# Shared-expert rows stored to their own DRAM tensor by the sync queue and summed into the final rows by accumulating DMAs

A Trainium2 kernel in raw Bass, reviewed for correctness before it was run.

## The reference

~~~python
import numpy as np
import jax
import jax.numpy as jnp
def _softmax(x, axis=-1):
    return jax.nn.softmax(x, axis=axis)
def _gelu(x):
    return jax.nn.gelu(x, approximate=True)
def _silu(x):
    return jax.nn.silu(x)
def _sigmoid(x):
    return jax.nn.sigmoid(x)
def _layernorm(x, axis=-1, eps=1e-05):
    m = jnp.mean(x, axis=axis, keepdims=True)
    v = jnp.var(x, axis=axis, keepdims=True)
    return (x - m) / jnp.sqrt(v + eps)
def _scatter_add(tgt, idx, src, axis=0):
    return tgt.at[idx].add(src)
def _segment_sum(src, seg, n):
    return jax.ops.segment_sum(src, seg, n)
kernel_name = 'mk_decoder_postln_d1_seqx_r4_336016'
def setup_inputs(seed: int=0):
    np.random.seed(seed)
    _w = jnp.asarray
    def _rec_inputs():
        import jax
        import jax.numpy as jnp
        _rk = jax.random.key(seed)
        x = 7.22e-05 + 1 * jax.random.normal(jax.random.fold_in(_rk, 1), (16, 256, 512), jnp.float32)
        _lenS = 256 - jax.random.randint(jax.random.fold_in(_rk, 7), (16,), 0, max(1, 256 // 4) + 1, jnp.int32)
        _lenS2 = 256 - jax.random.randint(jax.random.fold_in(_rk, 8), (16,), 0, max(1, 256 // 4) + 1, jnp.int32)
        _ctx_512P = jax.random.normal(jax.random.fold_in(_rk, 11), (16, 16, 128), jnp.float32)
        _ctx_512c = jax.random.dirichlet(jax.random.fold_in(_rk, 511), 0.3 * jnp.ones((16,), jnp.float32), (16, 256))
        _ctx_512t = jnp.einsum('bsk,bkd->bsd', _ctx_512c, _ctx_512P)
        _ctx_512t = _ctx_512t * jax.lax.rsqrt(jnp.mean(jnp.square(_ctx_512t)) + 1e-12) * 0.953939
        ctx_512 = -0.000514642 + 1.00011 * (_ctx_512t + 0.3 * jax.random.normal(jax.random.fold_in(_rk, 611), (16, 256, 128), jnp.float32))
        return (x, ctx_512)
    x, ctx_512 = _rec_inputs()
    def _L0_attn_setup():
        import jax, jax.numpy as jnp
        import numpy as np
        E = 512
        H = 3
        key = jax.random.key(seed)
        ks = jax.random.split(key, 6)
        B, N = (4, 512)
        x = jax.random.normal(ks[0], (B, N, E), dtype=jnp.float32)
        Wq = jax.random.normal(ks[1], (H, E, E), dtype=jnp.float32) * 0.02
        Wk = jax.random.normal(ks[2], (H, E, E), dtype=jnp.float32) * 0.02
        Wv = jax.random.normal(ks[3], (H, E, E), dtype=jnp.float32) * 0.02
        fc_w = jax.random.normal(ks[4], (E, E), dtype=jnp.float32) * 0.02
        fc_b = jax.random.normal(ks[5], (E,), dtype=jnp.float32) * 0.02
        return {'x': x, 'Wq': Wq, 'Wk': Wk, 'Wv': Wv, 'fc_w': fc_w, 'fc_b': fc_b}
    _L0_attn_all = _L0_attn_setup()
    _L0_attn_in = {k: v for k, v in _L0_attn_all.items() if k in ('Wq', 'Wk', 'Wv', 'fc_w', 'fc_b')}
    del _L0_attn_all
    def _L0_xattn_setup():
        import jax, jax.numpy as jnp
        import numpy as np
        B, S, H, NH, L = (2, 512, 512, 16, 128)
        HD = H // NH
        key = jax.random.key(seed)
        k1, k2, k3, k4, k5 = jax.random.split(key, 5)
        scale = 0.02
        return {'q': jax.random.normal(k1, (B, S, H), dtype=jnp.float32), 'latent_kv': jax.random.normal(k2, (B, S, L), dtype=jnp.float32), 'Wq': jax.random.normal(k3, (H, H), dtype=jnp.float32) * scale, 'Wkv_expand': jax.random.normal(k4, (2 * H, L), dtype=jnp.float32) * scale, 'Wout': jax.random.normal(k5, (H, H), dtype=jnp.float32) * scale}
    _L0_xattn_all = _L0_xattn_setup()
    _L0_xattn_in = {k: v for k, v in _L0_xattn_all.items() if k in ('Wq', 'Wkv_expand', 'Wout')}
    del _L0_xattn_all
    def _L0_ffn_setup():
        import jax, jax.numpy as jnp
        import numpy as np
        H = 512
        F = 352
        E = 64
        TOP_K = 6
        CAP = 128
        SCALE = 1.0
        F_SH = 2 * F
        B, S = (1, 512)
        key = jax.random.key(seed)
        ks = jax.random.split(key, 8)
        s = 0.02
        return {'hidden_states': jax.random.normal(ks[0], (B, S, H), jnp.float32), 'gate_w': jax.random.normal(ks[1], (E, H), jnp.float32) * s, 'w_gate': jax.random.normal(ks[2], (E, H, F), jnp.float32) * s, 'w_up': jax.random.normal(ks[3], (E, H, F), jnp.float32) * s, 'w_down': jax.random.normal(ks[4], (E, F, H), jnp.float32) * s, 'sh_gate': jax.random.normal(ks[5], (F_SH, H), jnp.float32) * s, 'sh_up': jax.random.normal(ks[6], (F_SH, H), jnp.float32) * s, 'sh_down': jax.random.normal(ks[7], (H, F_SH), jnp.float32) * s}
    _L0_ffn_all = _L0_ffn_setup()
    _L0_ffn_in = {k: v for k, v in _L0_ffn_all.items() if k in ('gate_w', 'w_gate', 'w_up', 'w_down', 'sh_gate', 'sh_up', 'sh_down')}
    del _L0_ffn_all
    return {'x': x, 'ctx_512': ctx_512, 'L0_attn_Wq': _L0_attn_in['Wq'], 'L0_attn_Wk': _L0_attn_in['Wk'], 'L0_attn_Wv': _L0_attn_in['Wv'], 'L0_attn_fc_w': _L0_attn_in['fc_w'], 'L0_attn_fc_b': _L0_attn_in['fc_b'], 'L0_xattn_Wq': _L0_xattn_in['Wq'], 'L0_xattn_Wkv_expand': _L0_xattn_in['Wkv_expand'], 'L0_xattn_Wout': _L0_xattn_in['Wout'], 'L0_ffn_gate_w': _L0_ffn_in['gate_w'], 'L0_ffn_w_gate': _L0_ffn_in['w_gate'], 'L0_ffn_w_up': _L0_ffn_in['w_up'], 'L0_ffn_w_down': _L0_ffn_in['w_down'], 'L0_ffn_sh_gate': _L0_ffn_in['sh_gate'], 'L0_ffn_sh_up': _L0_ffn_in['sh_up'], 'L0_ffn_sh_down': _L0_ffn_in['sh_down']}
def reference(x, ctx_512, L0_attn_Wq, L0_attn_Wk, L0_attn_Wv, L0_attn_fc_w, L0_attn_fc_b, L0_xattn_Wq, L0_xattn_Wkv_expand, L0_xattn_Wout, L0_ffn_gate_w, L0_ffn_w_gate, L0_ffn_w_up, L0_ffn_w_down, L0_ffn_sh_gate, L0_ffn_sh_up, L0_ffn_sh_down):
    import jax
    import jax.numpy as jnp
    def _L0_attn_ref(x, Wq, Wk, Wv, fc_w, fc_b):
        import jax, jax.numpy as jnp
        import numpy as np
        E = 512
        H = 3
        Q = jnp.einsum('bne,hde->hbnd', x, Wq)
        K = jnp.einsum('bne,hde->hbnd', x, Wk)
        V = jnp.einsum('bne,hde->hbnd', x, Wv)
        scale = 1.0 / jnp.sqrt(jnp.float32(E))
        scores = jnp.einsum('hbnd,hbmd->hbnm', Q, K) * scale
        w = jax.nn.softmax(scores, axis=2)
        attn = jnp.einsum('hbnm,hbmd->hbnd', w, V)
        mean = jnp.mean(attn, axis=0)
        return mean @ fc_w.T + fc_b
    def _L0_xattn_ref(q, latent_kv, Wq, Wkv_expand, Wout):
        import jax, jax.numpy as jnp
        import numpy as np
        B, S, H, NH, L = (2, 512, 512, 16, 128)
        HD = H // NH
        b, sq, _ = q.shape
        sk = latent_kv.shape[1]
        qp = q @ Wq.T
        kv = latent_kv @ Wkv_expand.T
        k, v = jnp.split(kv, 2, axis=-1)
        qh = qp.reshape(b, sq, NH, HD).transpose(0, 2, 1, 3)
        kh = k.reshape(b, sk, NH, HD).transpose(0, 2, 1, 3)
        vh = v.reshape(b, sk, NH, HD).transpose(0, 2, 1, 3)
        inv_sqrt_d = 1.0 / jnp.sqrt(jnp.float32(HD))
        scores = jnp.einsum('bhqd,bhkd->bhqk', qh, kh) * inv_sqrt_d
        causal = jnp.tril(jnp.ones((sq, sk), dtype=bool))
        scores = jnp.where(causal, scores, jnp.finfo(scores.dtype).min)
        attn = jax.nn.softmax(scores, axis=-1)
        out = jnp.einsum('bhqk,bhkd->bhqd', attn, vh)
        out = out.transpose(0, 2, 1, 3).reshape(b, sq, H)
        return out @ Wout.T
    def _L0_ffn_ref(hidden_states, gate_w, w_gate, w_up, w_down, sh_gate, sh_up, sh_down):
        import jax, jax.numpy as jnp
        import numpy as np
        H = 512
        F = 352
        E = 64
        TOP_K = 6
        CAP = 128
        SCALE = 1.0
        F_SH = 2 * F
        B, S = (1, 512)
        b, s, _ = hidden_states.shape
        x = hidden_states.reshape(-1, H)
        T = x.shape[0]
        logits = x.astype(jnp.float32) @ gate_w.astype(jnp.float32).T
        scores = jax.nn.softmax(logits, axis=-1)
        topk_w, topk_idx = jax.lax.top_k(scores, TOP_K)
        topk_w = topk_w * SCALE
        eid = topk_idx.reshape(-1)
        x_exp = jnp.repeat(x, TOP_K, axis=0)
        order = jnp.argsort(eid)
        eid_s = eid[order]
        counts = jnp.bincount(eid, length=E)
        starts = jnp.cumsum(counts) - counts
        pos = jnp.arange(T * TOP_K) - starts[eid_s]
        valid = pos < CAP
        pos_c = jnp.where(valid, pos, CAP)
        buf = jnp.zeros((E, CAP + 1, H), x.dtype).at[eid_s, pos_c].set(x_exp[order])
        g = jax.nn.silu(jnp.einsum('ech,ehf->ecf', buf, w_gate))
        u = jnp.einsum('ech,ehf->ecf', buf, w_up)
        d = jnp.einsum('ecf,efh->ech', g * u, w_down)
        out_s = jnp.where(valid[:, None], d[eid_s, pos_c], 0.0)
        out_exp = jnp.zeros_like(out_s).at[order].set(out_s)
        y = jnp.einsum('tkh,tk->th', out_exp.reshape(T, TOP_K, H), topk_w)
        y = y.astype(x.dtype).reshape(b, s, H)
        gs = jax.nn.silu(hidden_states @ sh_gate.T)
        us = hidden_states @ sh_up.T
        y = y + gs * us @ sh_down.T
        return y
    x = _layernorm(x + _L0_attn_ref(x, L0_attn_Wq, L0_attn_Wk, L0_attn_Wv, L0_attn_fc_w, L0_attn_fc_b), axis=-1)
    x = _layernorm(x + _L0_xattn_ref(x, ctx_512, L0_xattn_Wq, L0_xattn_Wkv_expand, L0_xattn_Wout), axis=-1)
    x = _layernorm(x + _L0_ffn_ref(x, L0_ffn_gate_w, L0_ffn_w_gate, L0_ffn_w_up, L0_ffn_w_down, L0_ffn_sh_gate, L0_ffn_sh_up, L0_ffn_sh_down), axis=-1)
    return x
_drawn_inputs = setup_inputs
def setup_inputs(seed=0):
    import zlib
    import numpy as np
    out = dict(_drawn_inputs(seed))
    spreads = {}
    factors = {'L0_attn_Wq': 8.0,
     'L0_attn_Wk': 8.0,
     'L0_attn_Wv': 7.444,
     'L0_attn_fc_w': 7.383,
     'L0_attn_fc_b': 2.756,
     'L0_xattn_Wq': 8.0,
     'L0_ffn_gate_w': 8.0,
     'L0_ffn_w_gate': 8.0,
     'L0_ffn_w_up': 8.0,
     'L0_ffn_w_down': 8.0}
    for name, (base, spread) in spreads.items():
        noise = np.random.default_rng([zlib.crc32(name.encode()), seed]).standard_normal(out[name].shape)
        drawn = base * np.exp(spread * noise) if base else spread * noise
        out[name] = jnp.asarray(drawn.astype(out[name].dtype))
    for name, factor in factors.items():
        out[name] = (out[name] * factor).astype(out[name].dtype)
    return out
~~~

## The kernel before

This version passed the check below.

Parts that the change does not touch are left out, as marked.

~~~python
import math
from contextlib import ExitStack
from dataclasses import dataclass
import concourse.bass as bass
from concourse import mybir
F32 = mybir.dt.float32
F16 = mybir.dt.float16
U32 = mybir.dt.uint32
ALU = mybir.AluOpType
ACT = mybir.ActivationFunctionType
AX = mybir.AxisListType
P = 128
B, N, E = 16, 256, 512
T = B * N
H = 3
NH, HD, L = 16, 32, 128
NX, F, TOPK, CAP = 64, 352, 6, 128
FS = 2 * F
EC = E // P
NB = N // P
FC = 3
F_START = [0, P, F - P]
SC6 = 6
S_START = [0, P, 2 * P, 3 * P, 4 * P, FS - P]
EPS = 1e-5
W_SCALE = 64.0
SLOTS = NX * CAP
DUMMY = T
NO_SLOT = 16384.0
PASSES = [(0, 0), (0, 1), (1, 0)]
BIAS_LOW = 32
class Memory:
    def __init__(self, nc, stack):
        self.nc, self.stack = nc, stack
    def sb(self, name, shape, dt):
        return self.stack.enter_context(self.nc.sbuf_tensor(name, shape, dt))
    def ps(self, name, shape, dt):
        return self.stack.enter_context(self.nc.psum_tensor(name, shape, dt))
    def sem(self, name):
        return self.nc.alloc_semaphore(name)
# ... lines 41 to 51 left out
class Loads:
    def __init__(self, m, am, z_cols, weights, shared):
# ... lines 54 to 63 left out
        at += down
        self.stage = dict(SG=am[:, at:at + half], SU=z_cols[:, 16384 - half:16384], SD=z_cols[:, 13312:16384])
        self.expert_out = am[:, at:at + 2 * E].rearrange("p (s n) -> p s n", s=2)
        self.shared_out = am[:, at + 2 * E:at + 6 * E].rearrange("p (s n) -> p s n", s=4)
# ... lines 68 to 70 left out
        self.w_in = {(k, s): m.sem(f"{k}{s}_in") for k in sizes for s in range(3)}
        self.shared_in = {k: m.sem(f"{k}_in") for k in ("SG", "SU", "SD")}
        self.blocks_in = [m.sem(f"x2T_blocks_in{s}") for s in range(2)]
    def land(self, m):
# ... lines 75 to 82 left out
        self.rows = [self.tile(k, 1)[:, 0, :] for k in range(T // P)]
    def tile(self, first, count):
        part, at = self.parts[min(first // PART, 2)], first - PART * min(first // PART, 2)
        return part[:, at:at + count, :]
    def shared_down(self, sp, sdT):
        dst, edge = self.stage["SD"].rearrange("p (c n) -> p c n", c=SC6), (SC6 - 1) * P
        rest = FS - edge
        sp.dma_start(dst[:, 0:SC6 - 1, :], sdT[0:edge, :].rearrange("(c p) n -> p c n", p=P))\
          .then_inc(self.shared_in["SD"], 16)
        for p0 in (0, P - rest):
            sp.dma_start(dst[p0:p0 + rest, SC6 - 1, :], sdT[edge:FS, :]).then_inc(self.shared_in["SD"], 16)
    def shared_gate(self, sp):
        sp.dma_start(self.stage["SG"].rearrange("p (c n) -> p c n", c=EC),
# ... lines 96 to 106 left out
    def down(self, sp, e):
# ... lines 108 to 111 left out
        sp.dma_start(to[FC * P - F:P, FC - 1, :],
                     w_down[e:e + 1, (FC - 1) * P:F, :].rearrange("o p n -> p (o n)"))\
          .then_inc(self.w_in["WD", e % 3], 16)
    def blocks(self, sp, x2T_d, g):
        sp.dma_start(self.x2t[g % 2][:, :, :, :, :].rearrange("p b a c n -> p b (a c n)"),
                     x2T_d[4 * g:4 * g + 4, :, :].rearrange("t p n -> p t n")).then_inc(self.blocks_in[g % 2], 16)
class Table:
    def __init__(self, m, table_d):
        self.dram = table_d
        self.slot = m.sb("slot_of_choice", [P, NB, TOPK], U32)
        self.record = m.sb("table_records", [P, NB, TOPK, 2], U32)
        self.ready = m.sem("records_ready")
        self.scattered = m.sem("records_scattered")
    def scatter(self, pool, first=0, count=NB * TOPK):
        for n in range(first, first + count):
            tb, c = n // TOPK, n % TOPK
            pool.indirect_dma_start(
                self.dram, bass.IndirectOffsetOnAxis(ap=self.slot[:, tb, c:c + 1], axis=0),
                self.record[:, tb, c, :], None, bounds_check=SLOTS - 1, oob_is_err=False)\
                .then_inc(self.scattered, 16)
def own_wait(eng, taken):
    eng.sem_inc(taken, 1)
def root_guess(dve, link, out, variance, tmp):
    v, bits = tmp[:, 0], tmp[:, 1]
    link(dve.tensor_scalar(v, variance, EPS, None, ALU.add))
    link(dve.tensor_scalar(bits.bitcast(U32), v.bitcast(U32), 1, None, ALU.logical_shift_right))
    return dve.tensor_scalar(out.bitcast(U32), bits.bitcast(U32), -1.0, float(0x5F3759DF), ALU.mult, ALU.add)
def inverse_root(dve, link, out, variance, tmp):
    v, t = tmp[:, 0], tmp[:, 2]
    link(root_guess(dve, link, out, variance, tmp))
    for _ in range(3):
        link(dve.tensor_tensor(t, out, out, ALU.mult))
        link(dve.scalar_tensor_tensor(t, t, -0.5, v, ALU.mult, ALU.mult))
        link(dve.scalar_tensor_tensor(out, t, 1.5, out, ALU.add, ALU.mult))
def refine_root(pool, link, out, v, t):
    for _ in range(3):
        link(pool.tensor_tensor(t, out, out, ALU.mult))
        link(pool.tensor_tensor(t, t, v, ALU.mult))
        link(pool.tensor_scalar(t, t, -0.5, 1.5, ALU.mult, ALU.add))
        link(pool.tensor_tensor(out, out, t, ALU.mult))
def build(nc, x, xT, ctxT, wq, wk, wv, fcT, fcb, xwqT, wkvT, woutT, gateT, w_gate, w_up, w_down,
          sgT, suT, sdT, out):
    x2_d = nc.dram_tensor("x2_rows", (T + CAP, E), F32).ap()
    x2T_d = nc.dram_tensor("x2_transposed", (T // P, P, 2 * EC * P), F16).ap()
    table_d = nc.dram_tensor("slot_table", (SLOTS, 2), U32).ap()
    moe_d = nc.dram_tensor("expert_sums", (T + CAP, E), F32).ap()
    with ExitStack() as outer:
        m = Memory(nc, outer)
        ident = m.sb("ident", [P, P], F32)
        z_cols = m.sb("scratch", [P, T // P * E], F32)[:, :]
        AM = H * EC * E
        am = m.sb("attention_then_expert_weights", [P, 2 * AM], F32)
        table = Table(m, table_d)
        loads = Loads(m, am, z_cols, dict(WG=w_gate, WU=w_up, WD=w_down), dict(SG=sgT, SU=suT, SD=sdT))
        with ExitStack() as s:
            mem = Memory(nc, s)
            w = dict(
                A=am[:, 0:AM].bitcast(F16).rearrange("p (a h c n) -> p a h c n", a=2, h=H, c=EC),
                M=am[:, AM:2 * AM].bitcast(F16).rearrange("p (a h c n) -> p a h c n", a=2, h=H, c=EC),
# ... lines 171 to 179 left out
                iota=mem.sb("expert_numbers", [P, NX], F32),
                first=mem.sb("first_slots", [P, NX], F32),
                token=mem.sb("token_numbers", [P, NB], F32),
                empty=mem.sb("empty_slots", [P, NX, 2], U32),
                zeros=mem.sb("zero_rows", [P, 2 * E], F32),
                xT_in=mem.sb("xT_in", [P, EC, N], F32),
                xs=mem.sb("xT_split", [P, 2, EC, N], F16),
                xT_loaded=mem.sem("xT_loaded"), xT_split=mem.sem("xT_split_done"), xfer=mem.sem("pool_high_half"),
            )
            with ExitStack() as t:
                folds = prepare(nc, Memory(nc, t), ident, w, z_cols, xT, wq, wk, wv, fcT, fcb, xwqT, wkvT, woutT,
                                gateT)
            ahead = Ahead()
            with ExitStack() as t:
                layers = attend(nc, Memory(nc, t), ident, w, z_cols, x, xT, ctxT, x2_d, x2T_d, table_d, moe_d,
                                loads, table, ahead, folds.signals)
        with ExitStack() as s:
            moe = experts(nc, Memory(nc, s), ident, loads, table, x2_d, x2T_d, table_d, moe_d, out,
                          ahead, layers.signals)
        with nc.Block() as block:
            @block.sync
            def _(sp):
                folds.sync(sp)
                layers.sync(sp)
                moe.sync(sp)
            @block.gpsimd
            def _(pool):
                folds.gpsimd(pool)
                layers.gpsimd(pool)
                moe.gpsimd(pool)
            @block.scalar
            def _(act):
                folds.scalar(act)
                layers.scalar(act)
                moe.scalar(act)
            @block.vector
            def _(dve):
                folds.vector(dve)
                layers.vector(dve)
                moe.vector(dve)
            @block.tensor
            def _(pe):
                folds.tensor(pe)
                layers.tensor(pe)
                moe.tensor(pe)
def prepare(nc, mem, ident, w, z_cols, xT, wq, wk, wv, fcT, fcb, xwqT, wkvT, woutT, gateT):
    NSTAGE = 4
# ... lines 227 to 245 left out
    CHUNKS = len(items)
# ... lines 247 to 254 left out
    items.append((rows(gateT), lambda k: w["gate"][:, k, :, :], EC * NX))
    slots += [(n % NSTAGE, 0) for n in range(2, len(items) - CHUNKS + 2)]
    folds = [(kind, h, c) for kind in ("M", "A") for h in range(H) for c in range(EC)]
    def operands_split(kind, h):
        return CHUNKS + (h if kind == "M" else H - 1 + 2 * (h + 1))
    staged = [mem.sem(f"staged{n}") for n in range(len(items))]
    high = mem.sem("weight_high_half")
    low = mem.sem("weight_low_half")
# ... lines 263 to 273 left out
    def on_sync(sp):
        for n in range(len(items)):
            if n >= CHUNKS:
                earlier = [m for m in range(n) if slots[m][0] == slots[n][0]]
# ... lines 278 to 284 left out
    def on_gpsimd(pool):
        step = mem.sem("pool_const_step")
        done = [0]
        def then_wait(ins):
            ins.then_inc(step, 1)
            done[0] += 1
            pool.wait_ge(step, done[0])
        then_wait(pool.memset(ident[:, :], 0.0))
        pool.affine_select(out=ident[:, :], in_=ident[:, :], compare_op=ALU.not_equal, fill=1.0,
                           base=0, pattern=[[-1, P]], channel_multiplier=1).then_inc(const, 1)
        pool.memset(w["zeros"][:, :], 0.0).then_inc(const, 1)
# ... lines 296 to 305 left out
        pool.wait_ge(const, 1)
        pool.tensor_copy(w["ident16"][:, :], ident[:, :]).then_inc(const, 1)
        then_wait(pool.memset(w["before"][:, :], 0.0))
        pool.affine_select(out=w["before"][:, :], in_=w["before"][:, :], compare_op=ALU.is_ge,
# ... lines 310 to 395 left out
PE_BODY = [
# ... lines 397 to 403 left out
PE_FIRST = [
# ... lines 405 to 408 left out
ACT_FIRST = [
# ... lines 410 to 413 left out
DVE_FIRST = [
# ... lines 415 to 419 left out
ACT_BODY = [
# ... lines 421 to 427 left out
DVE_BODY = [
# ... lines 429 to 437 left out
SCATTERS = [("SC", n, 1) for n in range(NB * TOPK)]
SCATTER_BEHIND = [
# ... lines 440 to 442 left out
SCATTER_BEHIND_LAST = [(-1, ("OUT", 1, 0))] * (NB * TOPK)
POOL_BODY = [
# ... lines 445 to 448 left out
PE_PREV = [
# ... lines 450 to 456 left out
ACT_PREV = [
# ... lines 458 to 464 left out
DVE_PREV = [
# ... lines 466 to 474 left out
POOL_PREV = [
# ... lines 476 to 479 left out
PE_LAST = [
# ... lines 481 to 485 left out
ACT_LAST = [
# ... lines 487 to 493 left out
DVE_LAST = [
# ... lines 495 to 502 left out
POOL_LAST = [
# ... lines 504 to 507 left out
PE_TAIL = [
# ... lines 509 to 511 left out
ACT_TAIL = [
# ... lines 513 to 515 left out
DVE_TAIL = [
# ... lines 517 to 520 left out
POOL_TAIL = [("SC", 0, NB * TOPK)]
EARLY = 5
EARLY_QUAD = [("SU", 0), ("SU", 1), ("SU", 2), ("SU", 3), ("SG", 4), ("SU", 4)]
EARLY_RING = 4
A_STEPS = {"Y", "V", "S", "S1", "S2", "O", "XS"}
C_STEPS = {"NX2", "ZH", "ZL", "ST2", "R", "RC", "RM", "CT", "RS", "SC"}
SHARED_STEPS = {"WS", "SG", "GC", "SU", "SH", "MO"}
X_SPLIT_BEHIND, CTX_SPLIT_BEHIND = ("O", 0, 0), ("OUT", 0, 0)
RING_STEPS = {"Y", "V", "S", "O", "Q", "K", "C", "MT", "AV", "OUT", "R", "CT"}
SPLIT_STEPS = {"Y", "V", "Q", "K", "C"}
RING = 4
RING_A, RING_B, RING_C = 20, 14, 2
LINKS_A, LINKS_B, LINKS_C = 20, 4, 26
# ... lines 534 to 539 left out
def attend(nc, mem, ident, w, spare, x, xT, ctxT, x2_d, x2T_d, table_d, moe_d, loads, table, ahead, folds):
# ... lines 541 to 632 left out
    class Body:
# ... lines 634 to 673 left out
        def bank(self, *step):
            return bank[(jobs_before(self.i) + self.ring.index(step)) % RING]
        def reuse(self, eng, *step):
            j = self.ring.index(step)
            if j >= RING and self.ring[j - RING][0] == "SG":
                eng.wait_ge(s_copied, self.ring[j - RING][1] + 1)
            elif j >= RING:
                eng.wait_ge(free, self.freed(*self.ring[j - RING]))
            elif self.is_(B + 1) and Body(B).ring[j - RING][0] == "SG":
                eng.wait_ge(s_copied, Body(B).ring[j - RING][1] + 1)
            elif not self.is_(0):
                eng.wait_ge(free, self.base() - min(len(p.freed_order) - 1 - p.freed_order.index(p.ring[j - RING])
                                                    for p in self.before()))
    def bodies(eng, emit):
        for i in range(B + 2):
            emit(Body(i))
    x_d = x.rearrange("(t p) e -> p t e", p=P)
    xT_d = xT.rearrange("(c p) t -> p c t", p=P)
    def on_sync(sp):
# ... lines 693 to 701 left out
        def emit(b):
# ... lines 703 to 717 left out
            if b.is_(B):
                sp.wait_ge(full, max(b.last_job("V", H - 1, 1), b.last_job("Y", H - 1, 1)))
                loads.shared_gate(sp)
                sp.wait_ge(x2T_stored, b.n(0, 0, 16, 1))
# ... lines 722 to 980 left out
    SC = 1.0 / math.sqrt(E)
# ... lines 982 to 1073 left out
    def on_vector(dve):
# ... lines 1075 to 1082 left out
        def emit(b):
# ... lines 1084 to 1101 left out
            for s in b.dve:
# ... lines 1103 to 1141 left out
                elif name == "O":
# ... lines 1143 to 1147 left out
                    dve.scalar_tensor_tensor(pre[:, g, :], o[:, :], 1.0 / H, x_in[:, g, :],
                                             ALU.mult, ALU.add).then_inc(free, 1)
                elif name == "LN" and g == 1:
                    dve.wait_ge(free, b.freed("O", 1, 0))
# ... lines 1152 to 1195 left out
                elif name == "OUT":
# ... lines 1197 to 1200 left out
                    dve.scalar_tensor_tensor(pre2[:, g, :], o[:, :], 1.0 / W_SCALE, residual[:, g, :],
                                             ALU.mult, ALU.add).then_inc(free, 1)
                elif name == "R":
                    dve.wait_ge(full, b.job(*s))
# ... lines 1205 to 1239 left out
                elif name == "CT":
# ... lines 1241 to 1243 left out
                    dve.tensor_tensor(slot[:, :, :], count,
                                      w["first"][:, :].unsqueeze(1).to_broadcast([P, NB, NX]),
                                      ALU.add).then_inc(free, 1)
                    link(dve.tensor_tensor(total[:, :], total[:, :], chosen[:, 0, :], ALU.add))
                    link(dve.tensor_tensor(total[:, :], total[:, :], chosen[:, 1, :], ALU.add))
# ... lines 1249 to 1272 left out
GROUP = 4
GROUPS = T // P // GROUP
AHEAD_JOBS = 4
BEFORE_EXPERTS = 16 + AHEAD_JOBS
LAST_GROUP = GROUPS - 1
LATE_DOWN = GROUPS - 2
LATE_BLOCKS = T // P - GROUP * LATE_DOWN
TILES = [4, 7, 5, 6, 6, 3, 1]
TILE_START = [sum(TILES[:n]) for n in range(len(TILES))]
STORES = [(0, 4), (4, 4), (8, 3), (11, 5), (16, 3), (19, 3), (22, 3), (25, 3), (28, 3), (31, 1)]
PART = 11
AHEAD = 3
OUTS = 3
FC_ROWS = FS - (SC6 - 1) * P
def shared_jobs():
    jobs = []
    for g in range(LAST_GROUP):
        first = 0 if g else EARLY
        for j in range(first, SC6 - 1):
            late = [("SH", g, j - 1)] if j > first else [("SH", g - 1, SC6 - 1)] if g else []
            jobs.append([("SG", g, j)])
            jobs.append(late + [("SU", g, j)])
            if g > 1 and 0 < j <= GROUP:
                jobs.append([("SD", g - 1, j - 1)])
        if g == 1:
            jobs += [[("SD", 0, b)] for b in range(GROUP)]
        jobs.append([("SP", g, SC6 - 1)] + [("SH", g, SC6 - 2)] * (first < SC6 - 1) + [("SH", g, SC6 - 1)] * (g == LAST_GROUP - 1))
    return jobs
def last_jobs():
# ... lines 1302 to 1308 left out
    order += [("ROWS", 1), ("SP", g, SC6 - 1), ("SH", g, SC6 - 2), ("NORM", 0), ("SH", g, SC6 - 1), ("NORM", 1)]
    summed = GROUP * LATE_DOWN
    for n in range(2, len(TILES)):
        while summed < TILE_START[n] + TILES[n]:
            order.append(("SD", summed // GROUP, summed % GROUP))
            summed += 1
        order += [("ROWS", n), ("NORM", n)]
    return order
def all_jobs():
    down = [("WS", "SD", c) for c in range(SC6)] + [("WG", 0), ("WU", 0), ("WD", 0)]
    shared = shared_jobs()
    order = []
# ... lines 1321 to 1327 left out
    for e in range(NX + 1):
# ... lines 1329 to 1340 left out
        if e + 1 < NX:
            order.append(("WG", e + 1))
        while done < len(left) and done * NX < (e + 1) * len(left):
            order += left[done]
            done += 1
# ... lines 1346 to 1354 left out
PE_JOBS = ("X", "G", "U", "HT", "D", "SG", "SU", "SP", "SD")
MOE = all_jobs()
def places(steps):
    return {s: n + 1 for n, s in enumerate(steps)}
MOE_JOBS = places(s for s in MOE if s[0] in PE_JOBS)
MOE_RING = list(MOE_JOBS)
MOE_SPLITS = places(s for s in MOE if s[0] in ("X", "HT", "SH"))
MOE_GATES = places(s for s in MOE if s[0] in ("G", "SG", "SP"))
MOE_UPS = places(s for s in MOE if s[0] in ("U", "SU", "SP"))
MOE_HIDDEN = places(s for s in MOE if s[0] == "SH")
MOE_WEIGHTS = places(s for s in MOE if s[0] in ("WG", "WU", "WD"))
MOE_SHARED = places(s for s in MOE if s[0] == "WS")
MOE_ADDS = places(s for s in MOE if s[0] == "D" or s[0] == "SD" and s[1] < LATE_DOWN and s[2] % 2)
MOE_GATHERS = places([("X", 0), ("X", 1)] + [("X", s[1] + 2) for s in MOE if s[0] == "X" and s[1] + 2 < NX])
MOE_FREED = places(s for s in MOE if s[0] in ("X", "HT", "D") or s[0] == "SD" and s[1] < LATE_DOWN)
def experts(nc, mem, ident, loads, table, x2_d, x2T_d, table_d, moe_d, out, ahead, layers):
    gu = loads.gate_up
    loads.land(mem)
    sd = mem.sb("shared_down", [P, 2, SC6, E], F16)
    wf, w_in = loads.wf, loads.w_in
    wh = dict(WG=mem.sb("w_gate_split", [P, 2, 2, EC * F], F16), WU=mem.sb("w_up_split", [P, 2, 2, EC * F], F16),
              WD=mem.sb("w_down_split", [P, 2, 2, FC * E], F16))
    x2t, hs, ssilu32, sd32 = loads.x2t, loads.hidden, loads.silu, loads.shared_out
    records = mem.sb("records", [P, NX, 2], U32)
    rows_of = mem.sb("rows_of_experts", [P, NX], U32)
    third = mem.sb("third_expert_out", [P, E], F32)
    d32 = [loads.expert_out[:, 0, :], loads.expert_out[:, 1, :], third[:, :]]
    xg = mem.sb("gathered", [P, AHEAD, E], F32)
# ... lines 1383 to 1385 left out
    hes = mem.sb("hidden_T_split", [P, 2, 2, FC, P], F16)
    sh32 = mem.sb("shared_hidden", [P, 2, GROUP * P], F32)
    banks = [mem.ps(f"moe_bank{n}", [P, 512], F32) for n in range(8)]
    shared_high, shared_low = mem.sem("shared_high"), mem.sem("shared_low")
    zero_rows = mem.sem("unused_down_rows_zero")
    records_in = mem.sem("records_in")
    w_high = mem.sem("expert_weight_high")
    w_low = mem.sem("expert_weight_low")
    index_ready = mem.sem("index_ready")
    gathered = [mem.sem(f"gathered{s}") for s in range(AHEAD)]
    full, high, free = mem.sem("moe_full"), mem.sem("moe_high"), mem.sem("moe_free")
    silu = mem.sem("silu_ready")
    prod = mem.sem("hidden_ready")
    hidden = mem.sem("shared_hidden_split")
    added = mem.sem("expert_added")
    a = loads.rows
    stats = mem.sb("final_stats", [P, T // P, 6], F32)
    mv = mem.sb("final_mean_var", [P, T // P, 2], F32)
    scale = mem.sb("final_scale", [P, T // P], F32)
    shift = mem.sb("final_shift", [P, T // P], F32)
    root_tmp = mem.sb("final_root_tmp", [P, 3, T // P], F32)
    rows_in = [mem.sem(f"rows_loaded{n}") for n in range(len(TILES))]
    guessed, pool_scaled = mem.sem("root_guessed"), mem.sem("row_scales_by_pool")
    pool_step = mem.sem("pool_step")
    normed = mem.sem("normed")
    stored = mem.sem("rows_stored")
    last_normed = mem.sem("last_normed")
    shared_added, late_stats = mem.sem("last_shared_added"), mem.sem("last_row_stats")
    final_step = mem.sem("final_step")
    taken = mem.sem("waits_taken_3")
    def bank_of(step):
        return banks[layers["bank_order"][(MOE_JOBS[step] - 1) % 8]]
    def tile_of(n):
        return slice(TILE_START[n], TILE_START[n] + TILES[n])
    def tile_with(k):
        return max(n for n in range(len(TILES)) if TILE_START[n] <= k)
    def blocks(n):
        return range(TILE_START[n], TILE_START[n] + TILES[n])
    def block_rows(d, first, count):
        return d[P * first:P * (first + count), :].rearrange("(r p) n -> p r n", r=count)
    def tile_rows(d, n):
        return block_rows(d, TILE_START[n], TILES[n])
    def up_of(g, j):
        return ("SP", g, 5) if j == 5 else ("SU", g, j)
    def down_piece(c):
        return loads.stage["SD"][:, c * E:(c + 1) * E], lambda a, p0=0: sd[p0:P, a, c, :]
    def on_sync(sp):
        sp.wait_ge(*layers["early_split"])
        sp.wait_ge(*layers["x2_stored"])
        sp.wait_ge(*layers["x2T_stored"])
        for e in range(2):
            loads.projection(sp, "WG", e)
            loads.projection(sp, "WU", e)
        sp.wait_ge(shared_low, len(MOE_SHARED))
        loads.projection(sp, "WG", 2)
        loads.projection(sp, "WU", 2)
        loads.down(sp, 2)
        sp.wait_ge(table.scattered, 16 * NB * TOPK * (B + 1))
        sp.dma_start(records[:, :, :], table_d.rearrange("(e p) c -> p e c", p=CAP))\
          .then_inc(records_in, 16)
        for step in MOE:
            if step in MOE_WEIGHTS and step[1] + 3 < NX:
                name, e = step
                sp.wait_ge(w_low, MOE_WEIGHTS[step])
                if name == "WD":
                    loads.down(sp, e + 3)
                else:
                    loads.projection(sp, name, e + 3)
            elif step[0] == "SP" and step[2] == SC6 - 1 and step[1] + 2 < GROUPS:
                sp.wait_ge(full, MOE_JOBS[step])
                loads.blocks(sp, x2T_d, step[1] + 2)
            elif step[0] == "ROWS":
                n = step[1]
                sp.wait_ge(added, 16 * len(MOE_ADDS))
                sp.dma_start(loads.tile(TILE_START[n], TILES[n]), tile_rows(moe_d, n)).then_inc(rows_in[n], 16)
        for first, count in STORES:
            if first + count <= TILE_START[-1]:
                sp.wait_ge(normed, first + count)
            else:
                sp.wait_ge(last_normed, TILES[-1])
            sp.dma_start(block_rows(out, first, count), loads.tile(first, count)).then_inc(stored, 16)
        sp.wait_ge(stored, 16 * len(STORES))
    def on_gpsimd(pool):
        def gather(e):
# ... lines 1470 to 1473 left out
            own_wait(pool, taken)
            pool.indirect_dma_start(xg[:, s, :], None, x2_d,
                                    bass.IndirectOffsetOnAxis(ap=rows_of[:, e:e + 1], axis=0),
                                    bounds_check=T + CAP - 1).then_inc(gathered[s], 16)
        def add_expert(e):
            n = MOE_ADDS["D", e]
            pool.wait_ge(free, MOE_FREED["D", e])
            if n > 1:
                pool.wait_ge(added, 16 * (n - 1))
            own_wait(pool, taken)
            pool.indirect_dma_start(moe_d, bass.IndirectOffsetOnAxis(ap=rows_of[:, e:e + 1], axis=0),
                                    d32[e % OUTS], None, bounds_check=T + CAP - 1,
                                    compute_op=ALU.add).then_inc(added, 16)
        def add_shared(g, b):
            n = MOE_ADDS["SD", g, b]
            t = GROUP * g + b - 1
            pool.wait_ge(free, MOE_FREED["SD", g, b])
            if n > 1:
                pool.wait_ge(added, 16 * (n - 1))
            own_wait(pool, taken)
            pool.dma_start(moe_d[t * P:(t + 2) * P, :].rearrange("(t p) n -> p t n", p=P),
                           sd32[:, b - 1:b + 1, :], accum_op=ALU.add).then_inc(added, 16)
        pool.wait_ge(table.ready, B + 1)
        table.scatter(pool)
        pool.wait_ge(records_in, 16)
        pool.tensor_copy(rows_of[:, :], records[:, :, 0]).then_inc(index_ready, 1)
        pool.wait_ge(index_ready, 1)
        for e in range(AHEAD):
            gather(e)
        for step in MOE:
            if step[0] == "X" and step[1] + AHEAD < NX:
                gather(step[1] + AHEAD)
            elif step[0] == "D":
                add_expert(step[1])
            elif step in MOE_ADDS:
                add_shared(step[1], step[2])
        pool.wait_ge(added, 16 * len(MOE_ADDS))
        links = [0]
        def link(ins):
            ins.then_inc(pool_step, 1)
            links[0] += 1
            pool.wait_ge(pool_step, links[0])
        for n in range(len(TILES) - 1):
            tile = tile_of(n)
            pool.wait_ge(guessed, n + 1)
            own_wait(pool, taken)
            refine_root(pool, link, scale[:, tile], root_tmp[:, 0, tile], root_tmp[:, 2, tile])
            link(pool.tensor_tensor(shift[:, tile], mv[:, tile, 0], scale[:, tile], ALU.mult))
            pool.tensor_scalar(shift[:, tile], shift[:, tile], -1.0, None, ALU.mult).then_inc(pool_scaled, 1)
    def job(pe, step):
        def product(out_, left, right, chunks):
            n = 0
            for c in range(chunks):
                for a, b in PASSES:
                    last = pe.matmul(out_, left(a, c), right(b, c), start=(n == 0),
                                     stop=(n == 3 * chunks - 1))
                    n += 1
            return last
        def bank_read(step):
# ... lines 1533 to 1536 left out
            else:
                pe.wait_ge(free, MOE_FREED[step])
        def shared_columns(step):
            name, g, j = step
            col = j * P if name != "SU" else FS + FC_ROWS + j * P
            return product(bank_of(step)[:, :].rearrange("p (b n) -> p b n", b=GROUP),
                           lambda a, c: gu[:, a, c, col:col + P],
                           lambda b, c: x2t[g % 2][:, :, b, c, :], EC)
# ... lines 1545 to 1548 left out
        else:
            pe.wait_ge(*layers["banks_freed"][layers["bank_order"][n - 1]])
        if name == "X":
            pe.wait_ge(gathered[e % AHEAD], 16 * (e // AHEAD + 1))
            for c in range(EC):
                last = pe.transpose(o[:, c * P:(c + 1) * P],
                                    xg[:, e % AHEAD, :].rearrange("p (q c) -> p c q", c=EC)[:, c, :],
                                    ident[:, :])
        elif name in ("G", "U"):
            pe.wait_ge(w_low, MOE_WEIGHTS["W" + name, e])
            if name == "G":
                pe.wait_ge(free, MOE_FREED["X", e])
            last = product(o[:, 0:F], lambda a, c: xgs[:, s, a, c, :],
                           lambda b, c: wh["W" + name][:, s, b, c * F:(c + 1) * F], EC)
        elif name == "HT":
            pe.wait_ge(prod, MOE_UPS["U", e])
            for f in range(FC):
                last = pe.transpose(o[:, f * P:(f + 1) * P], h32[:, s, F_START[f]:F_START[f] + P],
                                    ident[:, :])
        elif name == "D":
            pe.wait_ge(w_low, MOE_WEIGHTS["WD", e])
            pe.wait_ge(free, MOE_FREED["HT", e])
            last = product(o[:, :], lambda a, f: hes[:, s, a, f, :],
                           lambda b, f: wh["WD"][:, s, b, f * E:(f + 1) * E], FC)
        elif name in ("SG", "SU", "SP"):
            if name == "SG" and step[2] == 0:
                pe.wait_ge(loads.blocks_in[s], 16 * (e // 2 + 1))
            last = shared_columns(step)
        elif name == "SD":
            b0 = step[2] * P
            if step[2] == 0:
                pe.wait_ge(shared_low, len(MOE_SHARED))
            if step == ("SD", 0, 0):
                pe.wait_ge(*layers["early_split"])
            k = 0
            for f in range(SC6 - 1):
# ... lines 1585 to 1594 left out
        last.then_inc(full, 1)
    ahead.job = lambda pe, n: job(pe, MOE_RING[n])
    def on_tensor(pe):
        for step in MOE_RING[AHEAD_JOBS:]:
# ... lines 1599 to 1605 left out
    LOW = P - FC_ROWS
    def on_scalar(act):
        def high_of_hidden(step):
            _, g, j = step
            act.wait_ge(prod, MOE_UPS[up_of(g, j)])
            if (g, j) == (1, 0):
                act.wait_ge(*layers["x2T_stored"])
            if g >= 2:
                act.wait_ge(full, MOE_JOBS["SD", g - 2, GROUP - 1])
            p0 = LOW if j == 5 else 0
            slot = j % 2
            act.activation(hs[p0:P, g % 2, 0, j, :], sh32[p0:P, slot, :], ACT.Copy).then_inc(high, 1)
        def norm(n):
            act.wait_ge(pool_scaled, n + 1)
            for k in blocks(n):
                act.activation(a[k], a[k], ACT.Identity, scale=scale[:, k:k + 1], bias=shift[:, k:k + 1])\
                   .then_inc(normed, 1)
        act.wait_ge(*layers["early_split"])
        for step in MOE:
            name, e = step[0], step[1]
            if name == "NORM" and e < len(TILES) - 1:
                norm(e)
            elif name == "WS":
                c = step[2]
                act.wait_ge(loads.shared_in["SD"], 48)
                src, half = down_piece(c)
                act.activation(half(0), src, ACT.Copy, scale=W_SCALE).then_inc(shared_high, 1)
# ... lines 1633 to 1661 left out
                act.activation(ssilu32[rows, j % 2, :], bank_of(step)[of, :], ACT.Silu, scale=1.0 / W_SCALE)\
                   .then_inc(silu, 1)
    def on_vector(dve):
        links = [0]
        def link(ins):
            ins.then_inc(final_step, 1)
            links[0] += 1
            dve.wait_ge(final_step, links[0])
        def row_scales(n):
            tile = tile_of(n)
            early = [k for k in blocks(n) if k < T // P - LATE_BLOCKS]
            if early:
                dve.wait_ge(rows_in[n], 16)
            for k in early:
                last = dve.bn_stats(stats[:, k, :], a[k])
            if early:
                link(last)
            if len(early) < TILES[n]:
                dve.wait_ge(late_stats, TILE_START[n] + TILES[n] + LATE_BLOCKS - T // P)
            for k in blocks(n):
                last = dve.bn_aggr(mv[:, k, :], stats[:, k, :])
            link(last)
            if n < len(TILES) - 1:
                root_guess(dve, link, scale[:, tile], mv[:, tile, 1], root_tmp[:, :, tile]).then_inc(guessed, 1)
                return
            inverse_root(dve, link, scale[:, tile], mv[:, tile, 1], root_tmp[:, :, tile])
            link(dve.scalar_tensor_tensor(shift[:, tile], mv[:, tile, 0], -1.0, scale[:, tile],
                                          ALU.mult, ALU.mult))
            for k in blocks(n):
                dve.tensor_scalar(a[k], a[k], scale[:, k:k + 1], shift[:, k:k + 1], ALU.mult, ALU.add)\
                   .then_inc(last_normed, 1)
        dve.wait_ge(*layers["early_split"])
        dve.wait_ge(table.ready, B + 1)
        for step in MOE:
            name, e = step[0], step[1]
# ... lines 1697 to 1744 left out
            elif name == "D":
                dve.wait_ge(full, MOE_JOBS[step])
                if e == 0:
                    dve.wait_ge(records_in, 16)
                if e >= OUTS:
                    dve.wait_ge(added, 16 * MOE_ADDS["D", e - OUTS])
                dve.tensor_scalar(d32[e % OUTS], bank_of(step)[:, :], records[:, e:e + 1, 1].bitcast(F32),
                                  None, ALU.mult).then_inc(free, 1)
            elif name == "SD" and e >= LATE_DOWN:
                b = step[2]
                k = GROUP * e + b
                dve.wait_ge(full, MOE_JOBS[step])
                dve.wait_ge(rows_in[tile_with(k)], 16)
                dve.scalar_tensor_tensor(a[k], bank_of(step)[:, :], 1.0 / W_SCALE, a[k], ALU.mult, ALU.add)\
                   .then_inc(shared_added, 1)
                dve.wait_ge(shared_added, k + LATE_BLOCKS - T // P + 1)
                dve.bn_stats(stats[:, k, :], a[k]).then_inc(late_stats, 1)
            elif name == "SD":
                b = step[2]
                dve.wait_ge(full, MOE_JOBS[step])
                if e > 0:
                    dve.wait_ge(added, 16 * MOE_ADDS["SD", e - 1, b | 1])
                dve.tensor_scalar(sd32[:, b, :], bank_of(step)[:, :], 1.0 / W_SCALE, None, ALU.mult)\
                   .then_inc(free, 1)
    return Stage(on_sync, on_gpsimd, on_scalar, on_vector, on_tensor, dict())
def kernel(x, ctx_512, L0_attn_Wq, L0_attn_Wk, L0_attn_Wv, L0_attn_fc_w, L0_attn_fc_b, L0_xattn_Wq,
           L0_xattn_Wkv_expand, L0_xattn_Wout, L0_ffn_gate_w, L0_ffn_w_gate, L0_ffn_w_up, L0_ffn_w_down,
           L0_ffn_sh_gate, L0_ffn_sh_up, L0_ffn_sh_down):
    import numpy as np
    import concourse.bacc as bacc
    from concourse.bass_utils import run_bass_kernel_spmd
    def rows(a):
        return np.ascontiguousarray(a)
    flat = np.asarray(x).reshape(T, E)
# ... lines 1779 to 1789 left out
    args = [nc.dram_tensor(f"in_{k}", a.shape, mybir.dt.from_np(a.dtype), kind="ExternalInput").ap()
            for k, a in arrays.items()]
    out = nc.dram_tensor("out_rows_dram", (T, E), F32, kind="ExternalOutput").ap()
# ... lines 1793 to 1796 left out
~~~

## The change

The shared expert's down-projection results no longer go through the serial chain of accumulating DMAs into `moe_d` on the Pool queue. The sync queue now stores each pair of finished blocks plainly into a new DRAM tensor `shared_d`, so `added` counts only the 64 expert scatters. At the end, each tile of rows is loaded from `moe_d`, and Pool adds the matching rows of `shared_d` to it in SBUF with an accumulating DMA. The vector engine waits for that sum before it takes the row statistics.

~~~diff
--- before.py
+++ after.py
@@ -154,8 +154,9 @@
     x2_d = nc.dram_tensor("x2_rows", (T + CAP, E), F32).ap()
     x2T_d = nc.dram_tensor("x2_transposed", (T // P, P, 2 * EC * P), F16).ap()
     table_d = nc.dram_tensor("slot_table", (SLOTS, 2), U32).ap()
     moe_d = nc.dram_tensor("expert_sums", (T + CAP, E), F32).ap()
+    shared_d = nc.dram_tensor("shared_rows", (GROUP * LATE_DOWN * P, E), F32).ap()
     with ExitStack() as outer:
         m = Memory(nc, outer)
         ident = m.sb("ident", [P, P], F32)
         z_cols = m.sb("scratch", [P, T // P * E], F32)[:, :]
@@ -193,9 +194,9 @@
             with ExitStack() as t:
                 layers = attend(nc, Memory(nc, t), ident, w, z_cols, x, xT, ctxT, x2_d, x2T_d, table_d, moe_d,
                                 loads, table, ahead, folds.signals)
         with ExitStack() as s:
-            moe = experts(nc, Memory(nc, s), ident, loads, table, x2_d, x2T_d, table_d, moe_d, out,
+            moe = experts(nc, Memory(nc, s), ident, loads, table, x2_d, x2T_d, table_d, moe_d, shared_d, out,
                           ahead, layers.signals)
         with nc.Block() as block:
             @block.sync
             def _(sp):
@@ -1363,12 +1364,13 @@
 MOE_UPS = places(s for s in MOE if s[0] in ("U", "SU", "SP"))
 MOE_HIDDEN = places(s for s in MOE if s[0] == "SH")
 MOE_WEIGHTS = places(s for s in MOE if s[0] in ("WG", "WU", "WD"))
 MOE_SHARED = places(s for s in MOE if s[0] == "WS")
-MOE_ADDS = places(s for s in MOE if s[0] == "D" or s[0] == "SD" and s[1] < LATE_DOWN and s[2] % 2)
+MOE_ADDS = places(s for s in MOE if s[0] == "D")
+MOE_STORES = places(s for s in MOE if s[0] == "SD" and s[1] < LATE_DOWN and s[2] % 2)
 MOE_GATHERS = places([("X", 0), ("X", 1)] + [("X", s[1] + 2) for s in MOE if s[0] == "X" and s[1] + 2 < NX])
 MOE_FREED = places(s for s in MOE if s[0] in ("X", "HT", "D") or s[0] == "SD" and s[1] < LATE_DOWN)
-def experts(nc, mem, ident, loads, table, x2_d, x2T_d, table_d, moe_d, out, ahead, layers):
+def experts(nc, mem, ident, loads, table, x2_d, x2T_d, table_d, moe_d, shared_d, out, ahead, layers):
     gu = loads.gate_up
     loads.land(mem)
     sd = mem.sb("shared_down", [P, 2, SC6, E], F16)
     wf, w_in = loads.wf, loads.w_in
@@ -1397,15 +1399,17 @@
     silu = mem.sem("silu_ready")
     prod = mem.sem("hidden_ready")
     hidden = mem.sem("shared_hidden_split")
     added = mem.sem("expert_added")
+    shared_stored = mem.sem("shared_rows_stored")
     a = loads.rows
     stats = mem.sb("final_stats", [P, T // P, 6], F32)
     mv = mem.sb("final_mean_var", [P, T // P, 2], F32)
     scale = mem.sb("final_scale", [P, T // P], F32)
     shift = mem.sb("final_shift", [P, T // P], F32)
     root_tmp = mem.sb("final_root_tmp", [P, 3, T // P], F32)
     rows_in = [mem.sem(f"rows_loaded{n}") for n in range(len(TILES))]
+    rows_summed = [mem.sem(f"rows_summed{n}") for n in range(len(TILES))]
     guessed, pool_scaled = mem.sem("root_guessed"), mem.sem("row_scales_by_pool")
     pool_step = mem.sem("pool_step")
     normed = mem.sem("normed")
     stored = mem.sem("rows_stored")
@@ -1420,8 +1424,15 @@
     def tile_with(k):
         return max(n for n in range(len(TILES)) if TILE_START[n] <= k)
     def blocks(n):
         return range(TILE_START[n], TILE_START[n] + TILES[n])
+    def early_blocks(n):
+        return min(TILES[n], max(T // P - LATE_BLOCKS - TILE_START[n], 0))
+    def rows_ready(eng, n):
+        if early_blocks(n):
+            eng.wait_ge(rows_summed[n], 16)
+        else:
+            eng.wait_ge(rows_in[n], 16)
     def block_rows(d, first, count):
         return d[P * first:P * (first + count), :].rearrange("(r p) n -> p r n", r=count)
     def tile_rows(d, n):
         return block_rows(d, TILE_START[n], TILES[n])
@@ -1453,8 +1464,14 @@
                     loads.projection(sp, name, e + 3)
             elif step[0] == "SP" and step[2] == SC6 - 1 and step[1] + 2 < GROUPS:
                 sp.wait_ge(full, MOE_JOBS[step])
                 loads.blocks(sp, x2T_d, step[1] + 2)
+            elif step in MOE_STORES:
+                g, b = step[1], step[2]
+                t = GROUP * g + b - 1
+                sp.wait_ge(free, MOE_FREED[step])
+                sp.dma_start(shared_d[t * P:(t + 2) * P, :].rearrange("(t p) n -> p t n", p=P),
+                             sd32[:, b - 1:b + 1, :]).then_inc(shared_stored, 16)
             elif step[0] == "ROWS":
                 n = step[1]
                 sp.wait_ge(added, 16 * len(MOE_ADDS))
                 sp.dma_start(loads.tile(TILE_START[n], TILES[n]), tile_rows(moe_d, n)).then_inc(rows_in[n], 16)
@@ -1483,17 +1500,15 @@
             own_wait(pool, taken)
             pool.indirect_dma_start(moe_d, bass.IndirectOffsetOnAxis(ap=rows_of[:, e:e + 1], axis=0),
                                     d32[e % OUTS], None, bounds_check=T + CAP - 1,
                                     compute_op=ALU.add).then_inc(added, 16)
-        def add_shared(g, b):
-            n = MOE_ADDS["SD", g, b]
-            t = GROUP * g + b - 1
-            pool.wait_ge(free, MOE_FREED["SD", g, b])
-            if n > 1:
-                pool.wait_ge(added, 16 * (n - 1))
+        def sum_rows(n):
+            first = TILE_START[n]
+            count = early_blocks(n)
+            pool.wait_ge(rows_in[n], 16)
             own_wait(pool, taken)
-            pool.dma_start(moe_d[t * P:(t + 2) * P, :].rearrange("(t p) n -> p t n", p=P),
-                           sd32[:, b - 1:b + 1, :], accum_op=ALU.add).then_inc(added, 16)
+            pool.dma_start(loads.tile(first, count), block_rows(shared_d, first, count), accum_op=ALU.add)\
+                .then_inc(rows_summed[n], 16)
         pool.wait_ge(table.ready, B + 1)
         table.scatter(pool)
         pool.wait_ge(records_in, 16)
         pool.tensor_copy(rows_of[:, :], records[:, :, 0]).then_inc(index_ready, 1)
@@ -1504,18 +1519,20 @@
             if step[0] == "X" and step[1] + AHEAD < NX:
                 gather(step[1] + AHEAD)
             elif step[0] == "D":
                 add_expert(step[1])
-            elif step in MOE_ADDS:
-                add_shared(step[1], step[2])
         pool.wait_ge(added, 16 * len(MOE_ADDS))
+        pool.wait_ge(shared_stored, 16 * len(MOE_STORES))
         links = [0]
         def link(ins):
             ins.then_inc(pool_step, 1)
             links[0] += 1
             pool.wait_ge(pool_step, links[0])
+        sum_rows(0)
         for n in range(len(TILES) - 1):
             tile = tile_of(n)
+            if n + 1 < len(TILES) and early_blocks(n + 1):
+                sum_rows(n + 1)
             pool.wait_ge(guessed, n + 1)
             own_wait(pool, taken)
             refine_root(pool, link, scale[:, tile], root_tmp[:, 0, tile], root_tmp[:, 2, tile])
             link(pool.tensor_tensor(shift[:, tile], mv[:, tile, 0], scale[:, tile], ALU.mult))
@@ -1670,9 +1687,9 @@
         def row_scales(n):
             tile = tile_of(n)
             early = [k for k in blocks(n) if k < T // P - LATE_BLOCKS]
             if early:
-                dve.wait_ge(rows_in[n], 16)
+                rows_ready(dve, n)
             for k in early:
                 last = dve.bn_stats(stats[:, k, :], a[k])
             if early:
                 link(last)
@@ -1753,18 +1770,18 @@
             elif name == "SD" and e >= LATE_DOWN:
                 b = step[2]
                 k = GROUP * e + b
                 dve.wait_ge(full, MOE_JOBS[step])
-                dve.wait_ge(rows_in[tile_with(k)], 16)
+                rows_ready(dve, tile_with(k))
                 dve.scalar_tensor_tensor(a[k], bank_of(step)[:, :], 1.0 / W_SCALE, a[k], ALU.mult, ALU.add)\
                    .then_inc(shared_added, 1)
                 dve.wait_ge(shared_added, k + LATE_BLOCKS - T // P + 1)
                 dve.bn_stats(stats[:, k, :], a[k]).then_inc(late_stats, 1)
             elif name == "SD":
                 b = step[2]
                 dve.wait_ge(full, MOE_JOBS[step])
                 if e > 0:
-                    dve.wait_ge(added, 16 * MOE_ADDS["SD", e - 1, b | 1])
+                    dve.wait_ge(shared_stored, 16 * MOE_STORES["SD", e - 1, b | 1])
                 dve.tensor_scalar(sd32[:, b, :], bank_of(step)[:, :], 1.0 / W_SCALE, None, ALU.mult)\
                    .then_inc(free, 1)
     return Stage(on_sync, on_gpsimd, on_scalar, on_vector, on_tensor, dict())
 def kernel(x, ctx_512, L0_attn_Wq, L0_attn_Wk, L0_attn_Wv, L0_attn_fc_w, L0_attn_fc_b, L0_xattn_Wq,
~~~

## The check

The check is the build for the chip, then a run in the instruction-level simulator with its race detector on. The run must end, and the outputs must be finite and agree with the reference within bounds. The ways it can end:

A. it passes
B. a data race: two accesses to the same memory (SBUF, PSUM or DRAM) that nothing orders, a PSUM bank conflict among them
C. a semaphore race: a wait that different increments can meet, or an increment or clear that is not ordered with a wait and can change what the wait sees
D. deadlock or hang: instructions wait on each other for ever, whether the build finds the cycle, the simulator stops, or the run times out
E. NaN or inf turns up in an output or on the way
F. wrong values: finite, but they differ from the reference by more than the check allows
G. a read of memory that was never written or still holds another tile's data, or an access out of bounds
H. the build refuses the kernel: no space, an operand or instruction that the hardware rules do not allow, or a check of the builder such as low-precision accumulation
I. the chip stops the program with an error

## The review, before the run

**Counts.** `LATE_DOWN` is 6, so `MOE_STORES` has 12 entries: (0,1)=1, (0,3)=2, (1,1)=3 and so on. `MOE_ADDS` shrinks to 64 entries, and every visible use now indexes it with "D" only. `early_blocks` gives 4, 7, 5, 6, 2, 0, 0. The sum is 24, exactly the blocks that `shared_d` holds, so no unwritten row is read.

**Final rows.** `sum_rows(n)` waits for `rows_in[n]`, and each tile has its own `rows_summed[n]`. DVE waits for it in `rows_ready`, which also implies the load. Tiles 5 and 6 have no early blocks and wait for `rows_in`. Tile 4 mixes both kinds: its late blocks 24 to 27 wait for `rows_summed[4]`, while the sum touches only 22 and 23. Safe.

**Deadlock.** Pool issues `sum_rows(n + 1)` before it waits for `guessed` n+1. SD block 24 needs `rows_summed[4]`, issued once `guessed` is 3, and DVE reaches that block after NORM 3. Sync's new wait on `free` concerns a step at its own place in `MOE`, and weights needed up to there were requested earlier. No cycle.

**Shapes and numerics.** Both sides of the accumulate are [P, count, E] in F32, issued from Pool as accumulation requires. Only the order of addition changes. `shared_d` is read after `pool.wait_ge(shared_stored, 16 * len(MOE_STORES))`, the full total, which is sound.

**Reuse of `sd32`: least trusted.** The stores read `sd32[:, b-1:b+1, :]`, and DVE overwrites these halves one group later after

`dve.wait_ge(shared_stored, 16 * MOE_STORES["SD", e - 1, b | 1])`

These are intermediate values of one semaphore that all 12 store DMAs raise.

- Store 1, ("SD",0,1), is issued after its `free` value. Store 2, ("SD",0,3), is issued after its own `free` value. Nothing on sync waits for store 1 in between. DVE's SD steps of group 0 skip the wait because of `if e > 0`.
- DVE reaches ("SD",1,0) after ("SD",0,3), so both stores may be in flight. It waits for 16. Store 1 can supply 16, but so can store 2, or a mixture of the two.
- After the wait, DVE writes `sd32[:, 0, :]`, which store 1 may still be reading.
- The pattern repeats: ("SD",1,2) waits for 32 while store 3 may already be issued, since ("SD",1,1) has been freed.

The Trainium skill's page "DMA: Bandwidth & Descriptors" says that completion is not FIFO per issuing engine, and that two DMAs in flight on one semaphore can jointly satisfy a wait meant for the first. Issue order on sync therefore does not close this.

The old code did close it. `add_shared` held `pool.wait_ge(added, 16 * (n - 1))` before each DMA, so one increment was outstanding at a time. That wait went away together with the accumulation. Elsewhere the visible code mostly gives each slot its own semaphore (`rows_in`, `gathered`, `blocks_in`, `w_in`) or waits for a total (`stored`). One semaphore per half of `sd32`, or a sync wait for the previous store, would repair it.

In simulated time store 1 has probably landed long before, so values would likely be right. A detector that reasons on ordering would still object. If it treats DMAs of one queue as completing in order, this passes.

**Second doubt.** ROWS loads used to wait for the shared adds as well, through `added`. They now wait only for the experts. The parts that `loads.tile` slices (`self.parts`) are not shown. If a part overlaps `shared_out` in `am`, the last stores' reads and the row loads may be unordered. That would be a data race, later in the run.

**Smaller.** Eight more semaphores are allocated. The full count is not visible but is probably below the 256 on the core, of which some are reserved.

A 17%, B 11%, C 64%, D 2%, E 1%, F 1%, G 1%, H 2%, I 1%

Forecast: C

## The result

The version failed with a semaphore race.

~~~text
SemaphoreRace: DVE (I-11588) waits for semaphore $210 shared_rows_stored >= 16, which can be met by SP (I-436) (incremented it to 16) and also by SP (I-438) (incremented it to 32): on hardware the wait may pass after either.
~~~

## The repair

A later version passed the same check. Against the failing version:

~~~diff
--- before.py
+++ after.py
@@ -1394,19 +1394,19 @@
     w_high = mem.sem("expert_weight_high")
     w_low = mem.sem("expert_weight_low")
     index_ready = mem.sem("index_ready")
     gathered = [mem.sem(f"gathered{s}") for s in range(AHEAD)]
     full, high, free = mem.sem("moe_full"), mem.sem("moe_high"), mem.sem("moe_free")
     silu = mem.sem("silu_ready")
     prod = mem.sem("hidden_ready")
     hidden = mem.sem("shared_hidden_split")
     added = mem.sem("expert_added")
-    shared_stored = mem.sem("shared_rows_stored")
+    shared_stored = [mem.sem(f"shared_rows_stored{s}") for s in range(2)]
     a = loads.rows
     stats = mem.sb("final_stats", [P, T // P, 6], F32)
     mv = mem.sb("final_mean_var", [P, T // P, 2], F32)
     scale = mem.sb("final_scale", [P, T // P], F32)
     shift = mem.sb("final_shift", [P, T // P], F32)
     root_tmp = mem.sb("final_root_tmp", [P, 3, T // P], F32)
     rows_in = [mem.sem(f"rows_loaded{n}") for n in range(len(TILES))]
     rows_summed = [mem.sem(f"rows_summed{n}") for n in range(len(TILES))]
     guessed, pool_scaled = mem.sem("root_guessed"), mem.sem("row_scales_by_pool")
@@ -1464,19 +1464,19 @@
                     loads.projection(sp, name, e + 3)
             elif step[0] == "SP" and step[2] == SC6 - 1 and step[1] + 2 < GROUPS:
                 sp.wait_ge(full, MOE_JOBS[step])
                 loads.blocks(sp, x2T_d, step[1] + 2)
             elif step in MOE_STORES:
                 g, b = step[1], step[2]
                 t = GROUP * g + b - 1
                 sp.wait_ge(free, MOE_FREED[step])
                 sp.dma_start(shared_d[t * P:(t + 2) * P, :].rearrange("(t p) n -> p t n", p=P),
-                             sd32[:, b - 1:b + 1, :]).then_inc(shared_stored, 16)
+                             sd32[:, b - 1:b + 1, :]).then_inc(shared_stored[b // 2], 16)
             elif step[0] == "ROWS":
                 n = step[1]
                 sp.wait_ge(added, 16 * len(MOE_ADDS))
                 sp.dma_start(loads.tile(TILE_START[n], TILES[n]), tile_rows(moe_d, n)).then_inc(rows_in[n], 16)
         for first, count in STORES:
             if first + count <= TILE_START[-1]:
                 sp.wait_ge(normed, first + count)
             else:
                 sp.wait_ge(last_normed, TILES[-1])
@@ -1515,19 +1515,20 @@
         pool.wait_ge(index_ready, 1)
         for e in range(AHEAD):
             gather(e)
         for step in MOE:
             if step[0] == "X" and step[1] + AHEAD < NX:
                 gather(step[1] + AHEAD)
             elif step[0] == "D":
                 add_expert(step[1])
         pool.wait_ge(added, 16 * len(MOE_ADDS))
-        pool.wait_ge(shared_stored, 16 * len(MOE_STORES))
+        for s in range(2):
+            pool.wait_ge(shared_stored[s], 16 * LATE_DOWN)
         links = [0]
         def link(ins):
             ins.then_inc(pool_step, 1)
             links[0] += 1
             pool.wait_ge(pool_step, links[0])
         sum_rows(0)
         for n in range(len(TILES) - 1):
             tile = tile_of(n)
             if n + 1 < len(TILES) and early_blocks(n + 1):
@@ -1774,19 +1775,19 @@
                 rows_ready(dve, tile_with(k))
                 dve.scalar_tensor_tensor(a[k], bank_of(step)[:, :], 1.0 / W_SCALE, a[k], ALU.mult, ALU.add)\
                    .then_inc(shared_added, 1)
                 dve.wait_ge(shared_added, k + LATE_BLOCKS - T // P + 1)
                 dve.bn_stats(stats[:, k, :], a[k]).then_inc(late_stats, 1)
             elif name == "SD":
                 b = step[2]
                 dve.wait_ge(full, MOE_JOBS[step])
                 if e > 0:
-                    dve.wait_ge(shared_stored, 16 * MOE_STORES["SD", e - 1, b | 1])
+                    dve.wait_ge(shared_stored[b // 2], 16 * e)
                 dve.tensor_scalar(sd32[:, b, :], bank_of(step)[:, :], 1.0 / W_SCALE, None, ALU.mult)\
                    .then_inc(free, 1)
     return Stage(on_sync, on_gpsimd, on_scalar, on_vector, on_tensor, dict())
 def kernel(x, ctx_512, L0_attn_Wq, L0_attn_Wk, L0_attn_Wv, L0_attn_fc_w, L0_attn_fc_b, L0_xattn_Wq,
            L0_xattn_Wkv_expand, L0_xattn_Wout, L0_ffn_gate_w, L0_ffn_w_gate, L0_ffn_w_up, L0_ffn_w_down,
            L0_ffn_sh_gate, L0_ffn_sh_up, L0_ffn_sh_down):
     import numpy as np
     import concourse.bacc as bacc
     from concourse.bass_utils import run_bass_kernel_spmd
~~~

## Why

**The fault.** The change put 12 plain stores on the sync queue and let all of them raise one semaphore:

`sd32[:, b - 1:b + 1, :]).then_inc(shared_stored, 16)`

DVE then used intermediate values of that semaphore to decide when a half of `sd32` may be overwritten:

`dve.wait_ge(shared_stored, 16 * MOE_STORES["SD", e - 1, b | 1])`

**How the message comes about.** `MOE_STORES` numbers ("SD",0,1) as 1, ("SD",0,3) as 2 and ("SD",1,1) as 3. A wait value of 16 therefore belongs to group 1, blocks 0 and 1, which need store 1 to be finished. DVE meets it first at ("SD",1,0).

By then DVE has passed all four blocks of group 0, where `if e > 0` skips the wait. Sync issues store 1 after the `free` value of ("SD",0,1), and store 2 after that of ("SD",0,3). Nothing on sync waits for store 1 before store 2 goes out.

Both stores may thus be in flight when DVE waits for 16, and either can supply it. The message says this: the wait for `>= 16` can be met by SP I-436, which raised the semaphore to 16, and by SP I-438, which raised it to 32. In the order of issue those values fit stores 1 and 2.

The wait for 32 at ("SD",1,2) has the same weakness, because store 3 may be issued once ("SD",1,1) is freed. The tool named only the one wait.

The version before passed because `add_shared` and `add_expert` each held `pool.wait_ge(added, 16 * (n - 1))`. Only one DMA was outstanding on `added` at a time. The change moved the shared rows to another queue and semaphore without that wait.

**The repair.** `shared_stored` becomes two semaphores, one per half of `sd32`. Three lines do the work:

- The allocation as a list of two.
- The store raises `shared_stored[b // 2]`. Block 1 gives half 0 and block 3 gives half 1.
- DVE waits `dve.wait_ge(shared_stored[b // 2], 16 * e)`.

On half 0, the store of group e is issued only after `free` reports ("SD",e,1). DVE performs that step after its own wait for `16 * e` on the same half. So when DVE waits for `16 * e`, only stores of groups 0 to e-1 can have raised the semaphore, and by the same argument all but the last of these had finished. Half 1 works alike through ("SD",e,3). At most one increment is outstanding, so the wait has one meaning. This is a cure, not a silenced check, and the later version passed.

Pool's loop over both semaphores follows from the split: 6 stores per half, hence `16 * LATE_DOWN`. The old wait for `16 * len(MOE_STORES)` was a full total and was not the fault.

**Not settled.** No run shows a wrong value, so how often the early overwrite would happen is unknown. A sync wait for the previous store before each new one would also give the wait one meaning; that was not run.

## On a chip

It could do harm on a chip. The Trainium skill's page "DMA: Bandwidth & Descriptors" states that two DMAs in flight on one semaphore can jointly fill the count meant for the first, and reports stale data from this on trn2; here DVE could overwrite `sd32` while store 1 still reads it, leaving wrong rows in `shared_d`. No chip run of this kernel is shown, and the code puts other work between ("SD",0,3) and ("SD",1,0), so store 1 may usually have landed in time.

## The review in hindsight

The review was right, and the letter matched. The deciding step was to ask which DMAs can be outstanding when DVE waits for 16: "Store 1 can supply 16, but so can store 2, or a mixture of the two." It got there by numbering the stores, noting that `if e > 0` skips the wait in group 0, and seeing that sync does not wait between the two stores.

Comparing with the removed `pool.wait_ge(added, 16 * (n - 1))` then explained why the old version was sound. Both repairs it offered follow from that; the first is the one that passed.

Its second doubt did not come true: the later version keeps the ROWS load waiting for `added` alone and passes, so no race between the row loads and the stores' reads was reported there. The semaphore count proved harmless as well. The hedge "If it treats DMAs of one queue as completing in order, this passes" was settled against by the run, which does not take two stores issued by SP as ordered. There is no real flaw in the reasoning about the wait on `shared_stored`.

## What to carry to other kernels

When a DMA moves out of a serial chain into its own stream, look for the wait in the old chain that kept only one increment outstanding, because it may go away with the move. For every wait on an intermediate value of a DMA semaphore, list the DMAs that may be in flight at that point; if more than one can raise it, issue order on one queue does not make the wait sound. Give each reused buffer half its own semaphore, and check that the next DMA that raises it is issued only after the consumer has passed the wait. A wait for the full total, counting every DMA that ever raises the semaphore, does not have this ambiguity.
